# Layer-norm statistics moved from the Vector engine's bn_stats path to Scalar-engine accumulating activations, with separate statistics buffers and semaphores for each of the four norms

A Trainium2 kernel in raw Bass, reviewed for correctness before it was run.

## The reference

~~~python
import numpy as np
import jax
import jax.numpy as jnp
def _softmax(x, axis=-1):
    return jax.nn.softmax(x, axis=axis)
def _gelu(x):
    return jax.nn.gelu(x, approximate=True)
def _silu(x):
    return jax.nn.silu(x)
def _sigmoid(x):
    return jax.nn.sigmoid(x)
def _layernorm(x, axis=-1, eps=1e-05):
    m = jnp.mean(x, axis=axis, keepdims=True)
    v = jnp.var(x, axis=axis, keepdims=True)
    return (x - m) / jnp.sqrt(v + eps)
def _scatter_add(tgt, idx, src, axis=0):
    return tgt.at[idx].add(src)
def _segment_sum(src, seg, n):
    return jax.ops.segment_sum(src, seg, n)
kernel_name = 'mk_macaron_d1_jaxref_r4_499d14'
def setup_inputs(seed: int=0):
    np.random.seed(seed)
    _w = jnp.asarray
    def _L0_attn_setup():
        import jax, jax.numpy as jnp
        import numpy as np
        from jax import lax
        D_MODEL = 256
        D_STATE = 64
        D_CONV = 4
        EXPAND = 2
        D_INNER = D_MODEL * EXPAND
        BATCH = 2
        T = 256
        EPS = 1e-05
        key = jax.random.key(seed)
        ks = jax.random.split(key, 8)
        s = 0.02
        return {'x': jax.random.normal(ks[0], (BATCH, T, D_MODEL), jnp.float32), 'norm_w': jnp.ones((D_MODEL,), jnp.float32), 'norm_b': jnp.zeros((D_MODEL,), jnp.float32), 'Win': jax.random.normal(ks[1], (D_MODEL, 2 * D_INNER), jnp.float32) * s, 'conv_w': jax.random.normal(ks[2], (D_INNER, 1, D_CONV), jnp.float32) * s, 'conv_b': jnp.zeros((D_INNER,), jnp.float32), 'dt_w': jax.random.normal(ks[3], (D_INNER, D_INNER), jnp.float32) * s, 'dt_b': jnp.zeros((D_INNER,), jnp.float32), 'A_log': jnp.broadcast_to(jnp.log(jnp.arange(1, D_STATE + 1, dtype=jnp.float32))[None, :], (D_INNER, D_STATE)).copy(), 'D': jnp.ones((D_INNER,), jnp.float32), 'Bp': jax.random.normal(ks[4], (D_INNER, D_STATE), jnp.float32) * s, 'Cp': jax.random.normal(ks[5], (D_INNER, D_STATE), jnp.float32) * s, 'Wout': jax.random.normal(ks[6], (D_INNER, D_MODEL), jnp.float32) * s}
    _L0_attn_in = _L0_attn_setup()
    def _L0_ffn_setup():
        import jax, jax.numpy as jnp
        import numpy as np
        INT4_QMAX = 7.0
        def simulate_quantize_int4(w):
            scale = jnp.max(jnp.abs(w)) / INT4_QMAX
            q = jnp.clip(jnp.round(w / scale), -8.0, 7.0)
            return q * scale
        key = jax.random.key(seed)
        k_x, k_w, k_bias, k_a, k_b = jax.random.split(key, 5)
        d_in, features, rank = (256, 256, 16)
        x = jax.random.normal(k_x, (4, 2048, d_in), dtype=jnp.float32)
        kernel = jax.random.normal(k_w, (d_in, features), dtype=jnp.float32)
        bias = jax.random.normal(k_bias, (features,), dtype=jnp.float32)
        a = jax.random.normal(k_a, (d_in, rank), dtype=jnp.float32) * (1.0 / np.sqrt(d_in))
        b = jax.random.normal(k_b, (rank, features), dtype=jnp.float32) * 0.01
        return {'x': x, 'kernel': kernel, 'bias': bias, 'a': a, 'b': b}
    _L0_ffn_in = _L0_ffn_setup()
    _d = {'L0_attn_x': _L0_attn_in['x'], 'L0_attn_norm_w': _L0_attn_in['norm_w'], 'L0_attn_norm_b': _L0_attn_in['norm_b'], 'L0_attn_Win': _L0_attn_in['Win'], 'L0_attn_conv_w': _L0_attn_in['conv_w'], 'L0_attn_conv_b': _L0_attn_in['conv_b'], 'L0_attn_dt_w': _L0_attn_in['dt_w'], 'L0_attn_dt_b': _L0_attn_in['dt_b'], 'L0_attn_A_log': _L0_attn_in['A_log'], 'L0_attn_D': _L0_attn_in['D'], 'L0_attn_Bp': _L0_attn_in['Bp'], 'L0_attn_Cp': _L0_attn_in['Cp'], 'L0_attn_Wout': _L0_attn_in['Wout'], 'L0_ffn_kernel': _L0_ffn_in['kernel'], 'L0_ffn_bias': _L0_ffn_in['bias'], 'L0_ffn_a': _L0_ffn_in['a'], 'L0_ffn_b': _L0_ffn_in['b']}
    _x0 = _d['L0_attn_x']
    _d['L0_attn_x'] = jax.random.normal(jax.random.fold_in(jax.random.key(seed), 1), (16, 512, 256), dtype=_x0.dtype)
    del _x0
    return _d
def reference(L0_attn_x, L0_attn_norm_w, L0_attn_norm_b, L0_attn_Win, L0_attn_conv_w, L0_attn_conv_b, L0_attn_dt_w, L0_attn_dt_b, L0_attn_A_log, L0_attn_D, L0_attn_Bp, L0_attn_Cp, L0_attn_Wout, L0_ffn_kernel, L0_ffn_bias, L0_ffn_a, L0_ffn_b):
    def _L0_attn_ref(x, norm_w, norm_b, Win, conv_w, conv_b, dt_w, dt_b, A_log, D, Bp, Cp, Wout):
        import jax, jax.numpy as jnp
        import numpy as np
        from jax import lax
        D_MODEL = 256
        D_STATE = 64
        D_CONV = 4
        EXPAND = 2
        D_INNER = D_MODEL * EXPAND
        BATCH = 2
        T = 256
        EPS = 1e-05
        B_sz, T_len, _ = x.shape
        mu = jnp.mean(x, -1, keepdims=True)
        var = jnp.mean(jnp.square(x - mu), -1, keepdims=True)
        h = (x - mu) * lax.rsqrt(var + EPS) * norm_w + norm_b
        xz = h @ Win
        x_ssm, z = jnp.split(xz, 2, axis=-1)
        xc = jnp.pad(x_ssm, ((0, 0), (D_CONV - 1, 0), (0, 0))).transpose(0, 2, 1)
        xconv = lax.conv_general_dilated(xc, conv_w, (1,), 'VALID', dimension_numbers=('NCH', 'OIH', 'NCH'), feature_group_count=D_INNER)
        x_ssm = jax.nn.silu(xconv.transpose(0, 2, 1) + conv_b)
        dt = jax.nn.softplus(x_ssm @ dt_w + dt_b)
        A = -jnp.exp(A_log)
        Bt = x_ssm @ Bp
        Ct = x_ssm @ Cp
        def step(state, inp):
            x_t, dt_t, B_t, C_t = inp
            dA = jnp.exp(dt_t[:, :, None] * A[None])
            state = state * dA + (dt_t * x_t)[:, :, None] * B_t[:, None, :]
            y_t = jnp.einsum('bds,bs->bd', state, C_t)
            return (state, y_t)
        state0 = jnp.zeros((B_sz, D_INNER, D_STATE), x.dtype)
        xs = (x_ssm.transpose(1, 0, 2), dt.transpose(1, 0, 2), Bt.transpose(1, 0, 2), Ct.transpose(1, 0, 2))
        _, ys = lax.scan(step, state0, xs)
        y = ys.transpose(1, 0, 2)
        y = y + x_ssm * D[None, None, :]
        y = y * jax.nn.silu(z)
        return x + y @ Wout
    def _L0_ffn_ref(x, kernel, bias, a, b):
        import jax, jax.numpy as jnp
        import numpy as np
        INT4_QMAX = 7.0
        def simulate_quantize_int4(w):
            scale = jnp.max(jnp.abs(w)) / INT4_QMAX
            q = jnp.clip(jnp.round(w / scale), -8.0, 7.0)
            return q * scale
        w = simulate_quantize_int4(kernel)
        y = jnp.einsum('bsd,df->bsf', x, w) + bias
        lora = jnp.einsum('bsr,rf->bsf', jnp.einsum('bsd,dr->bsr', x, a), b)
        return y + lora
    x = L0_attn_x
    x = x + 0.5 * _L0_ffn_ref(_layernorm(x, axis=-1), L0_ffn_kernel, L0_ffn_bias, L0_ffn_a, L0_ffn_b)
    x = x + _L0_attn_ref(_layernorm(x, axis=-1), L0_attn_norm_w, L0_attn_norm_b, L0_attn_Win, L0_attn_conv_w, L0_attn_conv_b, L0_attn_dt_w, L0_attn_dt_b, L0_attn_A_log, L0_attn_D, L0_attn_Bp, L0_attn_Cp, L0_attn_Wout)
    x = x + 0.5 * _L0_ffn_ref(_layernorm(x, axis=-1), L0_ffn_kernel, L0_ffn_bias, L0_ffn_a, L0_ffn_b)
    return x
_drawn_inputs = setup_inputs
def setup_inputs(seed=0):
    import zlib
    import numpy as np
    out = dict(_drawn_inputs(seed))
    spreads = {'L0_attn_norm_w': (1.0, 0.6),
     'L0_attn_norm_b': (0.0, 0.8),
     'L0_attn_conv_b': (0.0, 0.8),
     'L0_attn_dt_b': (0.0, 0.8),
     'L0_attn_D': (1.0, 0.6)}
    factors = {'L0_attn_Win': 8.0,
     'L0_attn_conv_w': 8.0,
     'L0_attn_dt_w': 8.0,
     'L0_attn_A_log': 8.0,
     'L0_attn_Bp': 8.0,
     'L0_attn_Cp': 8.0,
     'L0_attn_Wout': 8.0,
     'L0_ffn_a': 8.0,
     'L0_ffn_b': 8.0}
    for name, (base, spread) in spreads.items():
        noise = np.random.default_rng([zlib.crc32(name.encode()), seed]).standard_normal(out[name].shape)
        drawn = base * np.exp(spread * noise) if base else spread * noise
        out[name] = jnp.asarray(drawn.astype(out[name].dtype))
    for name, factor in factors.items():
        out[name] = (out[name] * factor).astype(out[name].dtype)
    return out
~~~

## The kernel before

This version passed the check below.

~~~python
from contextlib import ExitStack
import concourse.bass as bass
from concourse import mybir
P = 128
NB, T, DM = 16, 512, 256
DI, DS, DC = 512, 64, 4
RANK = 16
EPS = 1e-5
QMAX = 7.0
ROUND = 12582912.0
KM, KI, NJ = DM // P, DI // P, T // P
GS = 4
NBLK = DS // GS
GN = NBLK * KI
START = 48
DAR, HR = 2, 4
PAIR = NJ // 2
fp32 = mybir.dt.float32
ALU = mybir.AluOpType
ACT = mybir.ActivationFunctionType
AX = mybir.AxisListType
def at(n):
    return START + n
def begin(nc, counters):
    with nc.Block() as block:
        @block.sync
        def _(sp):
            for s in counters:
                sp.sem_inc(s, START)
def tools(nc, ctx, counters=None):
    def sb(name, shape, dt=fp32):
        return ctx.enter_context(nc.sbuf_tensor(name, shape, dt))
    def pb(name, shape, dt=fp32):
        return ctx.enter_context(nc.psum_tensor(name, shape, dt))
    def sem(name):
        s = ctx.enter_context(nc.semaphore(name))
        if counters is not None:
            counters.append(s)
        return s
    return sb, pb, sem
def constants(nc, sb, pb, sem, w, c):
    wk, aT, lb = sb("wk", [P, KM, DM]), sb("aT", [RANK, DM]), sb("lb", [RANK, DM])
    wabs, wq = sb("wabs", [P, KM, DM]), sb("wq", [P, KM, DM])
    mx, mx1, one, sc, alog = sb("mx", [P, 1]), sb("mx1", [1, 1]), sb("one", [1, P]), sb("sc", [P, 4]), sb("alog", [P, KI, DS])
    biasr = sb("biasr", [1, DM])
    pm, pab = pb("pm", [P, 512]), pb("pab", [P, KM, DM])
    k_small, k_big, k_id, k_abs, k_chain = sem("k_small"), sem("k_big"), sem("k_id"), sem("k_abs"), sem("k_chain")
    k_row, k_col, k_ab, k_one, k_expA, k_d = sem("k_row"), sem("k_col"), sem("k_ab"), sem("k_one"), sem("k_expA"), sem("k_d")
    with nc.Block() as block:
        @block.sync
        def _(sp):
            small = [(wk[:, :, :], w["kernel"].rearrange("(k p) f -> p k f", p=P)), (aT[:, :], w["aT"]), (lb[:, :], w["b"]),
                     (biasr[:, :], w["bias"].rearrange("(o f) -> o f", o=1)),
                     (alog[:, :, :], w["A_log"].rearrange("(k p) s -> p k s", p=P)),
                     (c["conv_w"][:, :, :], w["conv_w"].rearrange("(k p) o j -> p k (o j)", p=P))]
            small += [(c[n][:, :], w[n].rearrange("(k p) -> p k", p=P)) for n in ("conv_b", "dt_b", "D", "norm_w", "norm_b")]
            with nc.allow_non_contiguous_dma(reason="a few KiB, once"):
                for dst, src in small:
                    sp.dma_start(dst, src).then_inc(k_small, 16)
            for dst, src in ((c["Win"][:, :, :], w["Win"].rearrange("(k p) m -> p k m", p=P)),
                             (c["dt_w"][:, :, :], w["dt_w"].rearrange("(k p) m -> p k m", p=P)),
                             (c["bc_w"][:, :, 0:DS], w["Bp"].rearrange("(k p) m -> p k m", p=P)),
                             (c["bc_w"][:, :, DS:2 * DS], w["Cp"].rearrange("(k p) m -> p k m", p=P)),
                             (c["Wout"][:, :, :], w["Wout"].rearrange("(k p) m -> p k m", p=P))):
                sp.dma_start(dst, src).then_inc(k_big, 16)
            sp.wait_ge(k_big, 5 * 16)
            sp.wait_ge(k_small, 11 * 16)
        @block.gpsimd
        def _(pool):
            nc.gpsimd.memset(c["ident"][:, :], 0.0).then_inc(k_id, 1)
            pool.wait_ge(k_id, 1)
            nc.gpsimd.affine_select(out=c["ident"][:, :], in_=c["ident"][:, :], compare_op=ALU.not_equal, fill=1.0,
                                    base=0, pattern=[[-1, P]], channel_multiplier=1).then_inc(k_id, 1)
        @block.scalar
        def _(act):
            act.wait_ge(k_small, 11 * 16)
            nc.scalar.activation(wabs[:, :, :], wk[:, :, :], ACT.Abs).then_inc(k_abs, 1)
            nc.scalar.activation(c["negA"][:, :, :], alog[:, :, :], ACT.Exp).then_inc(k_expA, 1)
        @block.tensor
        def _(pe):
            pe.wait_ge(k_id, 2)
            pe.wait_ge(k_chain, 1)
            nc.tensor.matmul(pm[0:1, 0:P], mx[:, :], c["ident"][:, :], start=True, stop=True).then_inc(k_row, 1)
            pe.wait_ge(k_one, 1)
            pe.wait_ge(k_chain, 2)
            nc.tensor.matmul(pm[:, P:P + 1], one[:, :], mx1[:, :], start=True, stop=True).then_inc(k_col, 1)
            pe.wait_ge(k_small, 11 * 16)
            for k in range(KM):
                nc.tensor.matmul(pab[:, k, :], aT[:, k * P:(k + 1) * P], lb[:, :], start=(k == 0), stop=(k == KM - 1),
                                 skip_group_check=True).then_inc(k_ab, 1)
        @block.vector
        def _(dve):
            n = [0]
            def link(ins):
                n[0] += 1
                ins.then_inc(k_chain, 1)
                dve.wait_ge(k_chain, n[0])
            nc.vector.memset(one[:, :], 1.0).then_inc(k_one, 1)
            dve.wait_ge(k_abs, 1)
            link(nc.vector.reduce_max(mx[:, :], wabs[:, :, :].rearrange("p k f -> p (k f)"), AX.X))
            dve.wait_ge(k_row, 1)
            link(nc.vector.reduce_max(mx1[:, :], pm[0:1, 0:P], AX.X))
            dve.wait_ge(k_col, 1)
            link(nc.vector.tensor_scalar(sc[:, 0:1], pm[:, P:P + 1], 1.0 / QMAX, None, ALU.mult))
            link(nc.vector.reciprocal(sc[:, 1:2], sc[:, 0:1]))
            link(nc.vector.tensor_scalar(sc[:, 2:3], sc[:, 0:1], 0.5, None, ALU.mult))
            link(nc.vector.tensor_scalar(wq[:, :, :], wk[:, :, :], sc[:, 1:2], ROUND, ALU.mult, ALU.add))
            link(nc.vector.tensor_scalar(wabs[:, :, :], wq[:, :, :], ROUND, QMAX, ALU.subtract, ALU.min))
            link(nc.vector.tensor_scalar(wq[:, :, :], wabs[:, :, :], -8.0, sc[:, 2:3], ALU.max, ALU.mult))
            dve.wait_ge(k_ab, KM)
            link(nc.vector.scalar_tensor_tensor(out=c["Wf"][:, :, :], in0=pab[:, :, :], scalar=0.5, in1=wq[:, :, :],
                                                op0=ALU.mult, op1=ALU.add))
            dve.wait_ge(k_small, 11 * 16)
            link(nc.vector.tensor_scalar(c["bias"][:, :], biasr[:, :], 0.5, None, ALU.mult))
            link(nc.vector.tensor_copy(c["ones"][:, :], one[:, :]))
            dve.wait_ge(k_expA, 1)
            link(nc.vector.tensor_scalar(c["negA"][:, :, :], c["negA"][:, :, :], -1.0, None, ALU.mult))
            dve.wait_ge(k_id, 2)
            for k in range(KI):
                for j in range(DC):
                    nc.vector.tensor_scalar(c["taps"][:, k, j, :], c["ident"][:, :], c["conv_w"][:, k, j:j + 1], None, ALU.mult).then_inc(k_d, 1)
            for k in range(KI):
                nc.vector.tensor_scalar(c["diagD"][:, k, :], c["ident"][:, :], c["D"][:, k:k + 1], None, ALU.mult).then_inc(k_d, 1)
def moments(nc, dve, tag, xs, st, mv, rs, count):
    for j in range(NJ):
        last = nc.vector.bn_stats(st[:, j, :], xs[:, j, :])
    last.then_inc(tag, 1)
    dve.wait_ge(tag, at(count + 1))
    nc.vector.memset(rs[:, :], 0.0)
    for j in range(NJ):
        last = nc.vector.bn_aggr(mv[:, j, :], st[:, j, :])
    last.then_inc(tag, 1)
def deviation(nc, act, tag, root, mv, sd, count):
    act.wait_ge(tag, at(count + 2))
    nc.scalar.activation(sd[:, :], mv[:, :, 1], ACT.Sqrt, bias=EPS).then_inc(root, 1)
def normalize(nc, dve, tag, root, xs, out, mv, sd, rs, done, count, seq):
    dve.wait_ge(root, at(seq + 1))
    nc.vector.reciprocal(rs[:, :], sd[:, :]).then_inc(tag, 1)
    dve.wait_ge(tag, at(count + 3))
    for j in range(NJ):
        last = nc.vector.tensor_scalar(out[:, j, :], xs[:, j, :], mv[:, j, 0:1], rs[:, j:j + 1], ALU.subtract, ALU.mult)
    last.then_inc(done, 1)
def layers(nc, sb, pb, sem, counters, c, dram):
    X, X1, XA = sb("X", [P, NJ, DM]), sb("X1", [P, NJ, DM]), sb("XA", [P, NJ, DM])
    X2 = sb("X2", [P, NJ, DM])
    XN, XNT = sb("XN", [P, NJ, DM]), sb("XNT", [P, KM, T])
    st, mv, sd, rs = sb("st", [P, NJ, 6]), sb("mv", [P, NJ, 2]), sb("sd", [P, NJ]), sb("rs", [P, NJ])
    cst, cmv, csd, crs = sb("cst", [P, NJ, 6]), sb("cmv", [P, NJ, 2]), sb("csd", [P, NJ]), sb("crs", [P, NJ])
    hT, U = sb("hT", [P, KM, T]), sb("U", [P, KI, T])
    xs = sb("xs", [P, 2, DC - 1 + T])
    zo, BC = sb("zo", [P, 2, T]), sb("BC", [P, T])
    absv, ev, lnv, ev1, relu = (sb(n, [P, T]) for n in ("absv", "ev", "lnv", "ev1", "relu"))
    dto, duo = sb("dto", [P, T]), sb("duo", [P, T])
    DT, DU, ZL = sb("DT", [P, KI, T]), sb("DU", [P, KI, T]), sb("ZL", [P, 2, T])
    Bb, Cb = sb("Bb", [P, 2, GS, T]), sb("Cb", [P, 2, GS, T])
    dA, H = sb("dA", [P, DAR, GS, T]), sb("H", [P, HR, GS, T])
    YG = sb("YG", [P, KI, T])
    Y = [pb(f"Y{k}", [P, T]) for k in range(KI)]
    pUB = pb("pUB", [P, 2, T])
    pP = pb("pP", [P, T])
    pA = pb("pA", [P, 2, DM])
    x_in, x1_done, r_done, r_st, h_out = sem("x_in"), sem("x1_done"), sem("r_done"), sem("r_st"), sem("h_out")
    ln1, ln2, ln3, root1, root2, root3, n1, n2, n3 = (sem(n) for n in ("ln1", "ln2", "ln3", "root1", "root2", "root3", "n1", "n2", "n3"))
    t1, t1_out, ffn1, t2 = sem("t1"), sem("t1_out"), sem("ffn1"), sem("t2")
    r_in, y_mm, x2_done, lnc, rootc, nc_done = sem("r_in"), sem("y_mm"), sem("x2_done"), sem("lnc"), sem("rootc"), sem("nc_done")
    tc, tc_out, ffnc, o_done, o_st = sem("tc"), sem("tc_out"), sem("ffnc"), sem("o_done"), sem("o_st")
    zero, mm_x, mm_z, mm_bc, mm_dt = sem("zero"), sem("mm_x"), sem("mm_z"), sem("mm_bc"), sem("mm_dt")
    xs_out, conv, u_done, z_done, bc_out = sem("xs_out"), sem("conv"), sem("u_done"), sem("z_done"), sem("bc_out")
    abs_done, relu_done, exp_done, ln_done, one_done = sem("abs_done"), sem("relu_done"), sem("exp_done"), sem("ln_done"), sem("one_done")
    soft1, soft2, dt_done, du_done = sem("soft1"), sem("soft2"), sem("dt_done"), sem("du_done")
    z_st, bc_st, dt_st, du_st = [sem(f"z_st{i}") for i in range(2)], sem("bc_st"), sem("dt_st"), sem("du_st")
    z_in, du_in = [sem(f"z_in{i}") for i in range(2)], [sem(f"du_in{k}") for k in range(KI)]
    bc_in = [sem(f"bc_in{i}") for i in range(2)]
    decay, forced, state_done, times_c, summed, skip, gated = (sem(n) for n in ("decay", "forced", "state_done", "times_c", "summed", "skip", "gated"))
    def tile_of(d, b, k):
        return dram[d][bass.ds(b, 1), k * P:(k + 1) * P, :].rearrange("o p t -> p (o t)")
    def tokens_of(d, b):
        return dram[d][bass.ds(b, 1)].rearrange("o (j p) d -> p (o j) d", p=P)
    def ffns(b):
        return min(b + 2, NB) if isinstance(b, int) else b + 2
    def steps(engine, step):
        step(-2, False, False, False, True)
        step(-1, False, False, True, True)
        step(0, True, False, True, True)
        with engine.Fori(1, NB - 2) as b:
            step(b, True, True, True, True)
        step(NB - 2, True, True, True, False)
        step(NB - 1, True, True, False, False)
        step(NB, False, True, False, False)
    begin(nc, counters)
    with nc.Block() as block:
        @block.sync
        def _(sp):
            def load_block(b, blk):
                for dst, lo in ((Bb, 0), (Cb, DS)):
                    src = dram["bc"][bass.ds(b, 1), lo + GS * blk:lo + GS * (blk + 1), :].rearrange("o s t -> o (s t)")
                    sp.dma_start(dst[:, blk % 2].rearrange("p s t -> p (s t)"), src.to_broadcast([P, GS * T])).then_inc(bc_in[blk % 2], 16)
            def load_z(b, k):
                sp.wait_ge(gated, at(KI * b + k - 1))
                sp.wait_ge(z_st[k % 2], at(16 * (2 * b + k // 2 + 1)))
                sp.dma_start(ZL[:, k % 2, :], tile_of("z", b, k)).then_inc(z_in[k % 2], 16)
            def load_du(b, k):
                sp.wait_ge(state_done, at(GS * (GN * b - KI + k + 1)))
                sp.wait_ge(dt_st, at(16 * (KI * b + k + 1)))
                sp.wait_ge(du_st, at(16 * (KI * b + k + 1)))
                sp.dma_start(DT[:, k, :], tile_of("dt", b, k)).then_inc(du_in[k], 16)
                sp.dma_start(DU[:, k, :], tile_of("du", b, k)).then_inc(du_in[k], 16)
            def store_z(q, m):
                sp.wait_ge(z_done, at(KI * q + m + 1))
                sp.dma_start(tile_of("z", q, m), zo[:, m % 2, :]).then_inc(z_st[m % 2], 16)
            def store_du(q, m):
                sp.wait_ge(dt_done, at(KI * q + m + 1))
                sp.dma_start(tile_of("dt", q, m), dto[:, :]).then_inc(dt_st, 16)
                sp.wait_ge(du_done, at(KI * q + m + 1))
                sp.dma_start(tile_of("du", q, m), duo[:, :]).then_inc(du_st, 16)
            def step(b, scan, close, proj, ffn):
                c_, q, a = b - 1, b + 1, b + 2
                for n in range(GN):
                    blk, k = n // KI, n % KI
                    if scan and k == 0 and blk < NBLK - 1:
                        sp.wait_ge(summed, at(GN * b + n))
                        load_block(b, blk + 1)
                    if close and n == 0:
                        sp.wait_ge(o_st, at(16 * c_))
                    if close and n < 2:
                        load_z(c_, 2 + n)
                    if close and n == 2:
                        sp.wait_ge(r_st, at(16 * c_ + 16))
                        sp.dma_start(X2[:, :, :], tokens_of("r", c_)).then_inc(r_in, 16)
                    if proj and n in (21, 23, 25, 27):
                        store_z(q, (n - 21) // 2)
                    if ffn and n == 5:
                        sp.wait_ge(x1_done, at(2 * a))
                        sp.dma_start(X[:, :, :], tokens_of("x", a)).then_inc(x_in, 16)
                    if scan and n in (28, 29):
                        load_z(b, n - 28)
                    if close and n == 30:
                        sp.wait_ge(o_done, at(2 * c_ + 2))
                        sp.dma_start(tokens_of("out", c_), X2[:, :, :]).then_inc(o_st, 16)
                    if proj and n == 32:
                        sp.wait_ge(bc_out, at(q + 1))
                        sp.dma_start(dram["bc"][bass.ds(q, 1)].rearrange("o p t -> p (o t)"), BC[:, :]).then_inc(bc_st, 16)
                    if proj and n in (35, 41, 47, 53):
                        store_du(q, (n - 35) // 6)
                    if ffn and n == 50:
                        sp.wait_ge(r_done, at(a + 1))
                        sp.dma_start(tokens_of("r", a), X1[:, :, :]).then_inc(r_st, 16)
                    if proj and n == GN - KI:
                        sp.wait_ge(summed, at(GN * q - KI))
                        sp.wait_ge(bc_st, at(16 * q + 16))
                        load_block(q, 0)
                    if proj and n >= GN - KI:
                        load_du(q, k)
            steps(sp, step)
            sp.wait_ge(o_st, at(16 * NB))
        @block.scalar
        def _(act):
            def take_xs(q, m):
                act.wait_ge(mm_x, at(KI * q + m + 1))
                act.wait_ge(conv, at(KI * q + m - 1))
                nc.scalar.activation(xs[:, m % 2, DC - 1:], pP[:, :], ACT.Copy).then_inc(xs_out, 1)
            def silu_u(q, m):
                act.wait_ge(conv, at(KI * q + m + 1))
                act.wait_ge(mm_dt, at(KI * q))
                act.wait_ge(du_done, at(KI * q))
                act.wait_ge(skip, at(KI * q))
                nc.scalar.activation(U[:, m, :], pP[:, :], ACT.Silu, bias=c["conv_b"][:, m:m + 1]).then_inc(u_done, 1)
            def silu_z(q, m):
                act.wait_ge(mm_z, at(KI * q + m + 1))
                act.wait_ge(z_st[m % 2], at(16 * (2 * q + m // 2)))
                nc.scalar.activation(zo[:, m % 2, :], pP[:, :], ACT.Silu).then_inc(z_done, 1)
            def softplus(q, m):
                n = KI * q + m
                v = pP[:, :]
                act.wait_ge(mm_dt, at(n + 1))
                act.wait_ge(dt_done, at(n))
                act.wait_ge(exp_done, at(n))
                nc.scalar.activation(absv[:, :], v, ACT.Abs, bias=c["dt_b"][:, m:m + 1]).then_inc(abs_done, 1)
                nc.scalar.activation(relu[:, :], v, ACT.Relu, bias=c["dt_b"][:, m:m + 1]).then_inc(relu_done, 1)
                act.wait_ge(abs_done, at(n + 1))
                nc.scalar.activation(ev[:, :], absv[:, :], ACT.Exp, scale=-1.0).then_inc(exp_done, 1)
                act.wait_ge(exp_done, at(n + 1))
                nc.scalar.activation(lnv[:, :], ev[:, :], ACT.Ln, bias=1.0).then_inc(ln_done, 1)
                nc.scalar.activation(ev1[:, :], ev[:, :], ACT.Copy, bias=1.0).then_inc(one_done, 1)
            def step(b, scan, close, proj, ffn):
                c_, q, a = b - 1, b + 1, b + 2
                for n in range(GN):
                    blk, k = n // KI, n % KI
                    if scan:
                        if blk == 0:
                            act.wait_ge(du_in[k], at(32 * b + 32))
                        act.wait_ge(state_done, at(GS * (GN * b + n + 1 - DAR)))
                        for j in range(GS):
                            last = nc.scalar.activation(dA[:, n % DAR, j, :], DT[:, k, :], ACT.Exp,
                                                        scale=c["negA"][:, k, GS * blk + j:GS * blk + j + 1])
                        last.then_inc(decay, 1)
                    if proj and n in (4, 6, 12, 14):
                        take_xs(q, (4, 6, 12, 14).index(n))
                    if proj and n in (8, 10, 16, 18):
                        silu_u(q, (8, 10, 16, 18).index(n))
                    if close and n == 15:
                        deviation(nc, act, lnc, rootc, cmv, csd, 3 * c_)
                    if close and n in (20, 23):
                        i = (n - 20) // 3
                        act.wait_ge(tc, at(2 * c_ + i + 1))
                        nc.scalar.activation(XNT[:, :, i * PAIR * P:(i + 1) * PAIR * P], pA[:, :, :], ACT.Copy).then_inc(tc_out, 1)
                    if proj and n in (20, 22, 24, 26):
                        silu_z(q, (n - 20) // 2)
                    if ffn and n == 21:
                        deviation(nc, act, ln1, root1, mv, sd, 3 * a)
                    if proj and n == 28:
                        act.wait_ge(mm_bc, at(q + 1))
                        act.wait_ge(bc_st, at(16 * q))
                        nc.scalar.activation(BC[:, :], pP[:, :], ACT.Copy).then_inc(bc_out, 1)
                    if proj and n in (31, 37, 43, 49):
                        softplus(q, (n - 31) // 6)
                    if ffn and n in (32, 35):
                        i = (n - 32) // 3
                        act.wait_ge(t1, at(2 * a + i + 1))
                        nc.scalar.activation(XNT[:, :, i * PAIR * P:(i + 1) * PAIR * P], pA[:, :, :], ACT.Copy).then_inc(t1_out, 1)
                    if ffn and n == 44:
                        deviation(nc, act, ln2, root2, mv, sd, 3 * a)
                    if ffn and n == 50:
                        deviation(nc, act, ln3, root3, mv, sd, 3 * a)
                    if ffn and n in (55, 58):
                        i = (n - 55) // 3
                        act.wait_ge(t2, at(2 * a + i + 1))
                        for k_ in range(KM):
                            last = nc.scalar.activation(hT[:, k_, i * PAIR * P:(i + 1) * PAIR * P], pA[:, k_, :], ACT.Identity,
                                                        scale=c["norm_w"][:, k_:k_ + 1], bias=c["norm_b"][:, k_:k_ + 1])
                        last.then_inc(h_out, 1)
            act.wait_ge(zero, at(1))
            steps(act, step)
        @block.vector
        def _(dve):
            def step(b, scan, close, proj, ffn):
                c_, q, a = b - 1, b + 1, b + 2
                for n in range(GN):
                    blk, k = n // KI, n % KI
                    if close and blk == 0:
                        dve.wait_ge(summed, at(GN * c_ + GN - KI + k + 1))
                        dve.wait_ge(z_in[k % 2], at(16 * (2 * c_ + k // 2 + 1)))
                        dve.wait_ge(y_mm, at(2 * c_))
                        nc.vector.tensor_tensor(YG[:, k, :], Y[k][:, :], ZL[:, k % 2, :], ALU.mult).then_inc(gated, 1)
                    if scan:
                        h = H[:, n % HR]
                        if blk == 0:
                            dve.wait_ge(du_in[k], at(32 * b + 32))
                        if k == 0:
                            dve.wait_ge(bc_in[blk % 2], at(32 * (b * (NBLK // 2) + blk // 2 + 1)))
                        dve.wait_ge(summed, at(GN * b + n + 1 - HR))
                        s = GS * (GN * b + n)
                        for j in range(0, GS, 2):
                            for i in range(j, j + 2):
                                dve.wait_ge(state_done, at(s + i - 1))
                                nc.vector.tensor_tensor(pUB[:, i % 2, :], Bb[:, blk % 2, i, :], DU[:, k, :], ALU.mult).then_inc(forced, 1)
                            if j == 0:
                                dve.wait_ge(decay, at(GN * b + n + 1))
                            for i in range(j, j + 2):
                                dve.wait_ge(forced, at(s + i + 1))
                                nc.vector.tensor_tensor_scan(h[:, i, :], dA[:, n % DAR, i, :], pUB[:, i % 2, :], 0.0,
                                                             ALU.mult, ALU.add).then_inc(state_done, 1)
                    if close and n in (8, 11):
                        i = (n - 8) // 3
                        dve.wait_ge(r_in, at(16 * c_ + 16))
                        dve.wait_ge(y_mm, at(2 * c_ + i + 1))
                        nc.vector.tensor_tensor(X2[:, 2 * i:2 * i + 2, :], X2[:, 2 * i:2 * i + 2, :], pA[:, :, :], ALU.add).then_inc(x2_done, 1)
                    if close and n == 12:
                        dve.wait_ge(x2_done, at(2 * c_ + 2))
                        dve.wait_ge(nc_done, at(c_))
                        moments(nc, dve, lnc, X2, cst, cmv, crs, 3 * c_)
                    if close and n == 16:
                        dve.wait_ge(t2, at(2 * ffns(b)))
                        normalize(nc, dve, lnc, rootc, X2, XN, cmv, csd, crs, nc_done, 3 * c_, c_)
                    if close and n in (25, 28):
                        i = (n - 25) // 3
                        dve.wait_ge(ffnc, at(2 * c_ + i + 1))
                        nc.vector.tensor_tensor(X2[:, 2 * i:2 * i + 2, :], X2[:, 2 * i:2 * i + 2, :], pA[:, :, :], ALU.add).then_inc(o_done, 1)
                    if ffn and n == 18:
                        dve.wait_ge(x_in, at(16 * a + 16))
                        dve.wait_ge(n3, at(a))
                        moments(nc, dve, ln1, X, st, mv, rs, 3 * a)
                    if proj and n in (32, 38, 44, 50):
                        m = KI * q + (n - 32) // 6
                        dve.wait_ge(one_done, at(m + 1))
                        nc.vector.scalar_tensor_tensor(out=ev1[:, :], in0=ev1[:, :], scalar=-1.0, in1=ev[:, :],
                                                       op0=ALU.add, op1=ALU.subtract).then_inc(soft1, 1)
                    if ffn and n == 22:
                        dve.wait_ge(tc, at(2 * a - 4))
                        dve.wait_ge(t2, at(2 * a))
                        normalize(nc, dve, ln1, root1, X, XN, mv, sd, rs, n1, 3 * a, a)
                    if ffn and n in (37, 40):
                        i = (n - 37) // 3
                        dve.wait_ge(ffn1, at(2 * a + i + 1))
                        dve.wait_ge(r_st, at(16 * a))
                        nc.vector.tensor_tensor(X1[:, 2 * i:2 * i + 2, :], X[:, 2 * i:2 * i + 2, :], pA[:, :, :], ALU.add).then_inc(x1_done, 1)
                    if ffn and n == 41:
                        dve.wait_ge(x1_done, at(2 * a + 2))
                        dve.wait_ge(n1, at(a + 1))
                        moments(nc, dve, ln2, X1, st, mv, rs, 3 * a)
                    if ffn and n == 46:
                        dve.wait_ge(r_done, at(a))
                        normalize(nc, dve, ln2, root2, X1, XA, mv, sd, rs, n2, 3 * a, a)
                    if ffn and n == 47:
                        dve.wait_ge(n2, at(a + 1))
                        moments(nc, dve, ln3, XA, st, mv, rs, 3 * a)
                    if ffn and n == 52:
                        dve.wait_ge(t1, at(2 * a + 2))
                        normalize(nc, dve, ln3, root3, XA, XN, mv, sd, rs, n3, 3 * a, a)
            nc.vector.memset(xs[:, :, 0:DC - 1], 0.0).then_inc(zero, 1)
            dve.wait_ge(zero, at(1))
            steps(dve, step)
        @block.gpsimd
        def _(pool):
            def step(b, scan, close, proj, ffn):
                q, a = b + 1, b + 2
                for n in range(GN):
                    blk, h = n // KI, H[:, n % HR]
                    if scan:
                        for j in range(0, GS, 2):
                            pool.wait_ge(state_done, at(GS * (GN * b + n) + j + 2))
                            nc.gpsimd.tensor_tensor(h[:, j:j + 2, :], h[:, j:j + 2, :], Cb[:, blk % 2, j:j + 2, :], ALU.mult).then_inc(times_c, 1)
                    if proj and n in (33, 39, 45, 51):
                        m = (n - 33) // 6
                        s = KI * q + m
                        pool.wait_ge(soft1, at(s + 1))
                        pool.wait_ge(ln_done, at(s + 1))
                        nc.gpsimd.tensor_tensor(lnv[:, :], lnv[:, :], ev1[:, :], ALU.subtract).then_inc(soft2, 1)
                        pool.wait_ge(soft2, at(s + 1))
                        pool.wait_ge(relu_done, at(s + 1))
                        pool.wait_ge(dt_st, at(16 * s))
                        nc.gpsimd.tensor_tensor(dto[:, :], lnv[:, :], relu[:, :], ALU.add).then_inc(dt_done, 1)
                        pool.wait_ge(dt_done, at(s + 1))
                        pool.wait_ge(du_st, at(16 * s))
                        nc.gpsimd.tensor_tensor(duo[:, :], dto[:, :], U[:, m, :], ALU.mult).then_inc(du_done, 1)
                    if ffn and n == 48:
                        pool.wait_ge(n2, at(a + 1))
                        nc.gpsimd.tensor_tensor(X1[:, :, :], X1[:, :, :], XA[:, :, :], ALU.add).then_inc(r_done, 1)
            steps(pool, step)
        @block.tensor
        def _(pe):
            def project(q, m, col, done):
                for k in range(KM):
                    last = nc.tensor.matmul(pP[:, :], c["Win"][:, k, col + m * P:col + (m + 1) * P], hT[:, k, :],
                                            start=(k == 0), stop=(k == KM - 1))
                last.then_inc(done, 1)
            def convolve(q, m):
                pe.wait_ge(xs_out, at(KI * q + m + 1))
                for j in range(DC):
                    last = nc.tensor.matmul(pP[:, :], c["taps"][:, m, j, :], xs[:, m % 2, j:j + T], start=(j == 0), stop=(j == DC - 1))
                last.then_inc(conv, 1)
            def project_u(weight, m, done):
                for k in range(KI):
                    last = nc.tensor.matmul(pP[:, :], weight[:, k, m * P:(m + 1) * P], U[:, k, :],
                                            start=(k == 0), stop=(k == KI - 1))
                last.then_inc(done, 1)
            def transpose(i, done):
                for j in range(PAIR):
                    for k in range(KM):
                        last = nc.tensor.transpose(pA[:, k, j * P:(j + 1) * P], XN[:, i * PAIR + j, k * P:(k + 1) * P], c["ident"][:, :])
                last.then_inc(done, 1)
            def feed_forward(i, done):
                for j in range(PAIR):
                    lo = (i * PAIR + j) * P
                    nc.tensor.matmul(pA[:, j, :], c["ones"][:, :], c["bias"][:, :], start=True, stop=False)
                    for k in range(KM):
                        last = nc.tensor.matmul(pA[:, j, :], XNT[:, k, lo:lo + P], c["Wf"][:, k, :], start=False, stop=(k == KM - 1))
                last.then_inc(done, 1)
            def step(b, scan, close, proj, ffn):
                c_, q, a = b - 1, b + 1, b + 2
                for n in range(GN):
                    blk, k = n // KI, n % KI
                    if scan and blk == 0:
                        pe.wait_ge(u_done, at(KI * b + k + 1))
                        pe.wait_ge(gated, at(KI * b - KI + k + 1))
                        nc.tensor.matmul(Y[k][:, :], c["diagD"][:, k, :], U[:, k, :], start=True, stop=False).then_inc(skip, 1)
                    if scan:
                        for j in range(GS):
                            if j % 2 == 0:
                                pe.wait_ge(times_c, at(2 * (GN * b + n) + j // 2 + 1))
                            last = nc.tensor.matmul(Y[k][:, :], c["ident"][:, :], H[:, n % HR, j, :],
                                                    start=False, stop=(blk == NBLK - 1 and j == GS - 1))
                        last.then_inc(summed, 1)
                    if proj and n in (0, 2, 8, 10):
                        m = (0, 2, 8, 10).index(n)
                        if m == 0:
                            pe.wait_ge(h_out, at(2 * q + 2))
                            pe.wait_ge(relu_done, at(KI * q))
                        pe.wait_ge(xs_out, at(KI * q + m))
                        pe.wait_ge(u_done, at(KI * q + (m if m == 2 else 0)))
                        project(q, m, 0, mm_x)
                    if proj and n in (4, 6, 12, 14):
                        m = (4, 6, 12, 14).index(n)
                        pe.wait_ge(xs_out, at(KI * q + (m // 2) * 2 + 2))
                        pe.wait_ge(u_done, at(KI * q + m))
                        convolve(q, m)
                    if proj and n in (16, 18, 20, 22):
                        m = (n - 16) // 2
                        pe.wait_ge(u_done, at(KI * q + KI))
                        pe.wait_ge(z_done, at(KI * q + m))
                        project(q, m, DI, mm_z)
                    if proj and n == 24:
                        pe.wait_ge(u_done, at(KI * q + KI))
                        pe.wait_ge(z_done, at(KI * q + KI))
                        project_u(c["bc_w"], 0, mm_bc)
                    if proj and n in (27, 32, 38, 44):
                        m = (27, 32, 38, 44).index(n)
                        pe.wait_ge(bc_out, at(q + 1))
                        pe.wait_ge(relu_done, at(KI * q + m))
                        project_u(c["dt_w"], m, mm_dt)
                    if close and n in (5, 8):
                        i = (n - 5) // 3
                        pe.wait_ge(gated, at(KI * c_ + KI))
                        pe.wait_ge(h_out, at(2 * ffns(b)))
                        pe.wait_ge(x2_done, at(2 * c_ + i))
                        for j in range(PAIR):
                            for k_ in range(KI):
                                last = nc.tensor.matmul(pA[:, j, :], YG[:, k_, (i * PAIR + j) * P:(i * PAIR + j + 1) * P],
                                                        c["Wout"][:, k_, :], start=(k_ == 0), stop=(k_ == KI - 1))
                        last.then_inc(y_mm, 1)
                    if close and n in (16, 19):
                        i = (n - 16) // 3
                        pe.wait_ge(nc_done, at(c_ + 1))
                        pe.wait_ge(x2_done, at(2 * c_ + 2))
                        pe.wait_ge(tc_out, at(2 * c_ + i))
                        transpose(i, tc)
                    if close and n in (22, 25):
                        i = (n - 22) // 3
                        pe.wait_ge(tc_out, at(2 * c_ + 2))
                        pe.wait_ge(o_done, at(2 * c_ + i))
                        feed_forward(i, ffnc)
                    if ffn and n in (28, 31):
                        i = (n - 28) // 3
                        pe.wait_ge(n1, at(a + 1))
                        pe.wait_ge(h_out, at(2 * a))
                        pe.wait_ge(o_done, at(2 * a - 4))
                        pe.wait_ge(t1_out, at(2 * a + i))
                        transpose(i, t1)
                    if ffn and n in (34, 37):
                        i = (n - 34) // 3
                        pe.wait_ge(t1_out, at(2 * a + 2))
                        pe.wait_ge(x1_done, at(2 * a + i))
                        feed_forward(i, ffn1)
                    if ffn and n in (50, 53):
                        i = (n - 50) // 3
                        pe.wait_ge(n3, at(a + 1))
                        pe.wait_ge(x1_done, at(2 * a + 2))
                        pe.wait_ge(h_out, at(2 * a + i))
                        transpose(i, t2)
            steps(pe, step)
def macaron(nc, w, out):
    dram = {"x": w["x"], "out": out}
    for name, shape in (("r", [NB, T, DM]), ("z", [NB, DI, T]), ("dt", [NB, DI, T]), ("du", [NB, DI, T]), ("bc", [NB, 2 * DS, T])):
        dram[name] = nc.dram_tensor("scratch_" + name, shape, fp32).ap()
    with ExitStack() as ctx:
        sb, _, _ = tools(nc, ctx)
        c = {n: sb("w_" + n, s) for n, s in (
            ("ident", [P, P]), ("taps", [P, KI, DC, P]), ("diagD", [P, KI, P]), ("negA", [P, KI, DS]), ("Wf", [P, KM, DM]), ("bias", [1, DM]), ("ones", [1, P]),
            ("conv_w", [P, KI, DC]), ("conv_b", [P, KI]), ("dt_b", [P, KI]), ("D", [P, KI]), ("norm_w", [P, KM]), ("norm_b", [P, KM]),
            ("Wout", [P, KI, DM]), ("Win", [P, KM, 2 * DI]), ("dt_w", [P, KI, DI]), ("bc_w", [P, KI, 2 * DS]))}
        with ExitStack() as own:
            constants(nc, *tools(nc, own), w, c)
        with ExitStack() as own:
            counters = []
            sb, pb, sem = tools(nc, own, counters)
            layers(nc, sb, pb, sem, counters, c, dram)
def kernel(**inputs):
    import numpy as np
    import concourse.bacc as bacc
    from concourse.bass_utils import run_bass_kernel_spmd
    given = {n.split("_", 2)[2] if not n.endswith("kernel") else "kernel": np.asarray(a) for n, a in inputs.items()}
    given["aT"] = given.pop("a").T
    nc = bacc.Bacc("TRN2", target_bir_lowering=False, num_devices=1)
    arrays, w = {}, {}
    for n, a in given.items():
        arrays["in_" + n] = np.ascontiguousarray(a)
        w[n] = nc.dram_tensor("in_" + n, a.shape, mybir.dt.from_np(a.dtype), kind="ExternalInput").ap()
    out = nc.dram_tensor("out", (NB, T, DM), fp32, kind="ExternalOutput").ap()
    macaron(nc, w, out)
    r = run_bass_kernel_spmd(nc, [arrays], core_ids=[0])
    return r.results[0]["out"]
~~~

## The change

The change takes the mean and variance work of all four layer norms off the Vector engine, which also runs the state scan, and gives it to the Scalar engine. A `Copy` scaled by -1/DM accumulates the negated mean, a `Square` biased by it accumulates the squared deviations, and a `Sqrt` folds in 1/DM and EPS. The Vector engine keeps only the reciprocal and the final `(x + mean) * rs`. Each norm now owns its mean, var, sd and rs, so the norms no longer wait on one another for shared statistics.

~~~diff
--- before.py
+++ after.py
@@ -120,33 +120,32 @@
                 for j in range(DC):
                     nc.vector.tensor_scalar(c["taps"][:, k, j, :], c["ident"][:, :], c["conv_w"][:, k, j:j + 1], None, ALU.mult).then_inc(k_d, 1)
             for k in range(KI):
                 nc.vector.tensor_scalar(c["diagD"][:, k, :], c["ident"][:, :], c["D"][:, k:k + 1], None, ALU.mult).then_inc(k_d, 1)
-def moments(nc, dve, tag, xs, st, mv, rs, count):
+def moments(nc, act, tag, root, x, junk, mean, var, sd, seq):
+    act.wait_ge(root, at(seq))
     for j in range(NJ):
-        last = nc.vector.bn_stats(st[:, j, :], xs[:, j, :])
+        last = nc.scalar.activation(junk[:, j, :], x[:, j, :], ACT.Copy, scale=-1.0 / DM, accum_out=mean[:, j:j + 1])
     last.then_inc(tag, 1)
-    dve.wait_ge(tag, at(count + 1))
-    nc.vector.memset(rs[:, :], 0.0)
+    act.wait_ge(tag, at(2 * seq + 1))
     for j in range(NJ):
-        last = nc.vector.bn_aggr(mv[:, j, :], st[:, j, :])
+        last = nc.scalar.activation(junk[:, j, :], x[:, j, :], ACT.Square, bias=mean[:, j:j + 1], accum_out=var[:, j:j + 1])
     last.then_inc(tag, 1)
-def deviation(nc, act, tag, root, mv, sd, count):
-    act.wait_ge(tag, at(count + 2))
-    nc.scalar.activation(sd[:, :], mv[:, :, 1], ACT.Sqrt, bias=EPS).then_inc(root, 1)
-def normalize(nc, dve, tag, root, xs, out, mv, sd, rs, done, count, seq):
+    act.wait_ge(tag, at(2 * seq + 2))
+    nc.scalar.activation(sd[:, :], var[:, :], ACT.Sqrt, scale=1.0 / DM, bias=EPS).then_inc(root, 1)
+def normalize(nc, dve, root, flip, x, out, mean, sd, rs, done, seq):
     dve.wait_ge(root, at(seq + 1))
-    nc.vector.reciprocal(rs[:, :], sd[:, :]).then_inc(tag, 1)
-    dve.wait_ge(tag, at(count + 3))
+    nc.vector.reciprocal(rs[:, :], sd[:, :]).then_inc(flip, 1)
+    dve.wait_ge(flip, at(seq + 1))
     for j in range(NJ):
-        last = nc.vector.tensor_scalar(out[:, j, :], xs[:, j, :], mv[:, j, 0:1], rs[:, j:j + 1], ALU.subtract, ALU.mult)
+        last = nc.vector.tensor_scalar(out[:, j, :], x[:, j, :], mean[:, j:j + 1], rs[:, j:j + 1], ALU.add, ALU.mult)
     last.then_inc(done, 1)
 def layers(nc, sb, pb, sem, counters, c, dram):
     X, X1, XA = sb("X", [P, NJ, DM]), sb("X1", [P, NJ, DM]), sb("XA", [P, NJ, DM])
     X2 = sb("X2", [P, NJ, DM])
     XN, XNT = sb("XN", [P, NJ, DM]), sb("XNT", [P, KM, T])
-    st, mv, sd, rs = sb("st", [P, NJ, 6]), sb("mv", [P, NJ, 2]), sb("sd", [P, NJ]), sb("rs", [P, NJ])
-    cst, cmv, csd, crs = sb("cst", [P, NJ, 6]), sb("cmv", [P, NJ, 2]), sb("csd", [P, NJ]), sb("crs", [P, NJ])
+    junk = sb("junk", [P, NJ, DM], mybir.dt.bfloat16)
+    norm1, norm2, norm3, normc = ([sb(f"{what}{i}", [P, NJ]) for what in ("mean", "var", "sd", "rs")] for i in ("1", "2", "3", "c"))
     hT, U = sb("hT", [P, KM, T]), sb("U", [P, KI, T])
     xs = sb("xs", [P, 2, DC - 1 + T])
     zo, BC = sb("zo", [P, 2, T]), sb("BC", [P, T])
     absv, ev, lnv, ev1, relu = (sb(n, [P, T]) for n in ("absv", "ev", "lnv", "ev1", "relu"))
@@ -159,11 +158,12 @@
     pUB = pb("pUB", [P, 2, T])
     pP = pb("pP", [P, T])
     pA = pb("pA", [P, 2, DM])
     x_in, x1_done, r_done, r_st, h_out = sem("x_in"), sem("x1_done"), sem("r_done"), sem("r_st"), sem("h_out")
-    ln1, ln2, ln3, root1, root2, root3, n1, n2, n3 = (sem(n) for n in ("ln1", "ln2", "ln3", "root1", "root2", "root3", "n1", "n2", "n3"))
+    (ln1, root1, flip1, n1), (ln2, root2, flip2, n2), (ln3, root3, flip3, n3), (lnc, rootc, flipc, nc_done) = (
+        [sem(f"{what}{i}") for what in ("ln", "root", "flip", "n")] for i in ("1", "2", "3", "c"))
     t1, t1_out, ffn1, t2 = sem("t1"), sem("t1_out"), sem("ffn1"), sem("t2")
-    r_in, y_mm, x2_done, lnc, rootc, nc_done = sem("r_in"), sem("y_mm"), sem("x2_done"), sem("lnc"), sem("rootc"), sem("nc_done")
+    r_in, y_mm, x2_done = sem("r_in"), sem("y_mm"), sem("x2_done")
     tc, tc_out, ffnc, o_done, o_st = sem("tc"), sem("tc_out"), sem("ffnc"), sem("o_done"), sem("o_st")
     zero, mm_x, mm_z, mm_bc, mm_dt = sem("zero"), sem("mm_x"), sem("mm_z"), sem("mm_bc"), sem("mm_dt")
     xs_out, conv, u_done, z_done, bc_out = sem("xs_out"), sem("conv"), sem("u_done"), sem("z_done"), sem("bc_out")
     abs_done, relu_done, exp_done, ln_done, one_done = sem("abs_done"), sem("relu_done"), sem("exp_done"), sem("ln_done"), sem("one_done")
@@ -298,17 +298,23 @@
                         take_xs(q, (4, 6, 12, 14).index(n))
                     if proj and n in (8, 10, 16, 18):
                         silu_u(q, (8, 10, 16, 18).index(n))
                     if close and n == 15:
-                        deviation(nc, act, lnc, rootc, cmv, csd, 3 * c_)
+                        act.wait_ge(x2_done, at(2 * c_ + 2))
+                        act.wait_ge(nc_done, at(c_))
+                        mean, var, sd, _ = normc
+                        moments(nc, act, lnc, rootc, X2, junk, mean, var, sd, c_)
                     if close and n in (20, 23):
                         i = (n - 20) // 3
                         act.wait_ge(tc, at(2 * c_ + i + 1))
                         nc.scalar.activation(XNT[:, :, i * PAIR * P:(i + 1) * PAIR * P], pA[:, :, :], ACT.Copy).then_inc(tc_out, 1)
                     if proj and n in (20, 22, 24, 26):
                         silu_z(q, (n - 20) // 2)
                     if ffn and n == 21:
-                        deviation(nc, act, ln1, root1, mv, sd, 3 * a)
+                        act.wait_ge(x_in, at(16 * a + 16))
+                        act.wait_ge(n1, at(a))
+                        mean, var, sd, _ = norm1
+                        moments(nc, act, ln1, root1, X, junk, mean, var, sd, a)
                     if proj and n == 28:
                         act.wait_ge(mm_bc, at(q + 1))
                         act.wait_ge(bc_st, at(16 * q))
                         nc.scalar.activation(BC[:, :], pP[:, :], ACT.Copy).then_inc(bc_out, 1)
@@ -318,11 +324,17 @@
                         i = (n - 32) // 3
                         act.wait_ge(t1, at(2 * a + i + 1))
                         nc.scalar.activation(XNT[:, :, i * PAIR * P:(i + 1) * PAIR * P], pA[:, :, :], ACT.Copy).then_inc(t1_out, 1)
                     if ffn and n == 44:
-                        deviation(nc, act, ln2, root2, mv, sd, 3 * a)
+                        act.wait_ge(x1_done, at(2 * a + 2))
+                        act.wait_ge(n2, at(a))
+                        mean, var, sd, _ = norm2
+                        moments(nc, act, ln2, root2, X1, junk, mean, var, sd, a)
                     if ffn and n == 50:
-                        deviation(nc, act, ln3, root3, mv, sd, 3 * a)
+                        act.wait_ge(n2, at(a + 1))
+                        act.wait_ge(n3, at(a))
+                        mean, var, sd, _ = norm3
+                        moments(nc, act, ln3, root3, XA, junk, mean, var, sd, a)
                     if ffn and n in (55, 58):
                         i = (n - 55) // 3
                         act.wait_ge(t2, at(2 * a + i + 1))
                         for k_ in range(KM):
@@ -364,50 +376,39 @@
                         i = (n - 8) // 3
                         dve.wait_ge(r_in, at(16 * c_ + 16))
                         dve.wait_ge(y_mm, at(2 * c_ + i + 1))
                         nc.vector.tensor_tensor(X2[:, 2 * i:2 * i + 2, :], X2[:, 2 * i:2 * i + 2, :], pA[:, :, :], ALU.add).then_inc(x2_done, 1)
-                    if close and n == 12:
-                        dve.wait_ge(x2_done, at(2 * c_ + 2))
-                        dve.wait_ge(nc_done, at(c_))
-                        moments(nc, dve, lnc, X2, cst, cmv, crs, 3 * c_)
                     if close and n == 16:
                         dve.wait_ge(t2, at(2 * ffns(b)))
-                        normalize(nc, dve, lnc, rootc, X2, XN, cmv, csd, crs, nc_done, 3 * c_, c_)
+                        mean, _, sd, rs = normc
+                        normalize(nc, dve, rootc, flipc, X2, XN, mean, sd, rs, nc_done, c_)
                     if close and n in (25, 28):
                         i = (n - 25) // 3
                         dve.wait_ge(ffnc, at(2 * c_ + i + 1))
                         nc.vector.tensor_tensor(X2[:, 2 * i:2 * i + 2, :], X2[:, 2 * i:2 * i + 2, :], pA[:, :, :], ALU.add).then_inc(o_done, 1)
-                    if ffn and n == 18:
-                        dve.wait_ge(x_in, at(16 * a + 16))
-                        dve.wait_ge(n3, at(a))
-                        moments(nc, dve, ln1, X, st, mv, rs, 3 * a)
                     if proj and n in (32, 38, 44, 50):
                         m = KI * q + (n - 32) // 6
                         dve.wait_ge(one_done, at(m + 1))
                         nc.vector.scalar_tensor_tensor(out=ev1[:, :], in0=ev1[:, :], scalar=-1.0, in1=ev[:, :],
                                                        op0=ALU.add, op1=ALU.subtract).then_inc(soft1, 1)
                     if ffn and n == 22:
                         dve.wait_ge(tc, at(2 * a - 4))
                         dve.wait_ge(t2, at(2 * a))
-                        normalize(nc, dve, ln1, root1, X, XN, mv, sd, rs, n1, 3 * a, a)
+                        mean, _, sd, rs = norm1
+                        normalize(nc, dve, root1, flip1, X, XN, mean, sd, rs, n1, a)
                     if ffn and n in (37, 40):
                         i = (n - 37) // 3
                         dve.wait_ge(ffn1, at(2 * a + i + 1))
                         dve.wait_ge(r_st, at(16 * a))
                         nc.vector.tensor_tensor(X1[:, 2 * i:2 * i + 2, :], X[:, 2 * i:2 * i + 2, :], pA[:, :, :], ALU.add).then_inc(x1_done, 1)
-                    if ffn and n == 41:
-                        dve.wait_ge(x1_done, at(2 * a + 2))
-                        dve.wait_ge(n1, at(a + 1))
-                        moments(nc, dve, ln2, X1, st, mv, rs, 3 * a)
                     if ffn and n == 46:
                         dve.wait_ge(r_done, at(a))
-                        normalize(nc, dve, ln2, root2, X1, XA, mv, sd, rs, n2, 3 * a, a)
-                    if ffn and n == 47:
-                        dve.wait_ge(n2, at(a + 1))
-                        moments(nc, dve, ln3, XA, st, mv, rs, 3 * a)
+                        mean, _, sd, rs = norm2
+                        normalize(nc, dve, root2, flip2, X1, XA, mean, sd, rs, n2, a)
                     if ffn and n == 52:
                         dve.wait_ge(t1, at(2 * a + 2))
-                        normalize(nc, dve, ln3, root3, XA, XN, mv, sd, rs, n3, 3 * a, a)
+                        mean, _, sd, rs = norm3
+                        normalize(nc, dve, root3, flip3, XA, XN, mean, sd, rs, n3, a)
             nc.vector.memset(xs[:, :, 0:DC - 1], 0.0).then_inc(zero, 1)
             dve.wait_ge(zero, at(1))
             steps(dve, step)
         @block.gpsimd
~~~

## The check

The check is the build for the chip, then a run in the instruction-level simulator with its race detector on. The run must end, and the outputs must be finite and agree with the reference within bounds. The ways it can end:

A. it passes
B. a data race: two accesses to the same memory (SBUF, PSUM or DRAM) that nothing orders, a PSUM bank conflict among them
C. a semaphore race: a wait that different increments can meet, or an increment or clear that is not ordered with a wait and can change what the wait sees
D. deadlock or hang: instructions wait on each other for ever, whether the build finds the cycle, the simulator stops, or the run times out
E. NaN or inf turns up in an output or on the way
F. wrong values: finite, but they differ from the reference by more than the check allows
G. a read of memory that was never written or still holds another tile's data, or an access out of bounds
H. the build refuses the kernel: no space, an operand or instruction that the hardware rules do not allow, or a check of the builder such as low-precision accumulation
I. the chip stops the program with an error

## The review, before the run

**Arithmetic.** `scale=-1.0 / DM` with `accum_out=mean` gives minus the mean. `Square` with `bias=mean` sums (x-mu)^2. `Sqrt` with `scale=1.0 / DM, bias=EPS` gives sqrt(var+eps). `normalize` uses `ALU.add, ALU.mult`, which matches the sign. The bf16 `junk` is never read. The Trainium skill (ScalarE activation tables) says the accumulator adds the fp32 results, so bf16 output does not coarsen the statistics. Each `accum_out` column is wholly written before it is read.

**Statistics buffers inside `moments`.** The Square pass reads `mean` only after `act.wait_ge(tag, at(2 * seq + 1))`. `Sqrt` reads `var` only after `at(2 * seq + 2)`. The Trainium skill (VectorE: DVE Perf Modes) records stale reads of a ScalarE accumulator output without such a wait; here the waits exist. One increment on the last of four activations relies on in-order completion, as `decay` already did.

**`junk`, shared by four norms.** Only the Scalar engine writes it. Copy and Square are split by the first tag wait. One call's Square pass is finished before the next call's Copy, by the second.

**Reuse on the next trip.** `root >= at(seq)` protects `var` from the previous `Sqrt`. The waits on `n1`, `n2`, `n3` at `at(a)` and on `nc_done` at `at(c_)` protect `mean` and `sd` from the previous normalize. `rs` is rewritten by DVE after `root >= at(seq + 1)`. The Scalar engine raised that only after seeing the previous normalize finish, so the order carries through.

**Vector-engine waits that were removed.**
- `x_in`, `x1_done`, `n2` and `x2_done` are now waited on by the Scalar engine before `moments`, and reach DVE through `root`.
- The old `n3 >= at(a)` also kept XA from being overwritten. At n=22 DVE waits `t2 >= at(2 * a)`, and the Tensor engine waited for `n3` before those transposes, so the write at n=46 stays ordered.

**Data tiles now read by the Scalar engine.**
- X is reloaded after `x1_done >= at(2 * a)`, which follows `root1`.
- X1 is changed by gpsimd after `n2 >= at(a + 1)`, which follows `root2`.
- XA is rewritten a trip later, after `root3`.
- X2 is changed at n=25, after `rootc`.

**Counts.** Each norm runs 16 times. `ln*` rises by 2 per call, `root*`, `flip*` and `n*` by 1, matching `2*seq+2` and `seq+1`. The new semaphores pass through `counters`, so all start at 48. Each has a single incrementing engine.

**Deadlock.**
- Scalar n=15 waits for DVE n=11, n=44 for DVE n=40, and n=50 for DVE n=46.
- DVE n=16, 22, 46 and 52 wait for Scalar n=15, 21, 44 and 50.
- The decay issued at n already needs DVE through n-2, so these waits point backwards. DVE at n=52 needs decay 52, which follows Scalar n=50 without a cycle.
- The steps without scan (-2 and -1) keep the same order, as does step NB, which has no scan either.

**PSUM.** `moments` touches none, so there is no new bank pairing.

**SBUF space, the place that deserves the least trust.**
- The weights take 38016 bytes per partition. The layer tensors without statistics or `junk` take 172056, together 210072.
- `junk` adds 2048 and sixteen [P, 4] tensors add 256, for 212376.
- The Trainium skill (SBUF — State Buffer) leaves about 208 KiB, so a few hundred bytes remain.
- With every tensor rounded to 32 bytes the sum is 212736, which still fits, by roughly a hundred bytes. Rounding to 64 would give 213440 and fail.
- An fp32 `junk` would not fit; the bf16 one does under the likely rounding.

**Builder rules.** `Copy` with a float operand and `Sqrt` with `bias=EPS` were already accepted. `Square` takes a [P, 1] fp32 bias, and the accumulator outputs are fp32. A new combination is `Copy` with `accum_out`, which looks ordinary.

A 0.80, B 0.05, C 0.01, D 0.02, E 0.01, F 0.02, G 0.01, H 0.07, I 0.01.

Forecast: A

## The result

The version passed the check.

## Why

The run ended, raised no race and agreed with the reference. The explanations below come from reading the code; no run with a part left out is shown, so the effect of each slip is not run.

**Inside `moments`.** Four Copies write `mean`, and four Squares read it as their bias. `act.wait_ge(tag, at(2 * seq + 1))` stands between them, and `at(2 * seq + 2)` stands before `Sqrt` reads `var`. Both waits are on one engine. Without the first, the Squares could read an old `mean`. The same two waits order the writes to `junk`, both within a call and between the four norms that share it.

**From one trip to the next.** `act.wait_ge(root, at(seq))` orders the new statistics after the previous `Sqrt`. The call-site waits `n1 >= at(a)`, `nc_done >= at(c_)`, `n2 >= at(a)` and `n3 >= at(a)` order the new `mean` and `sd` after the Vector engine's last reads. At `seq` 0 all of these equal START, 48, which `begin` has set. Had a call site copied the wait for `n2 >= at(a + 1)` onto the norm that itself produces `n2`, that norm would wait for its own result.

**Waits that left the Vector engine.** `x_in`, `x1_done`, `x2_done` and the `n2` before the third norm now stand on the Scalar engine, and `root` carries them on to `normalize`. The removed `n3 >= at(a)` is replaced for XA: the Vector engine waits `t2 >= at(2 * a)` at n=22, and the Tensor engine issued those transposes only after `n3 >= at(a)`. XA is written later, at n=46. The removed `n1 >= at(a + 1)` before the second norm guarded the shared `st`, `mv` and `rs`, which are gone. The tiles are protected as well: X, X1 and X2 change or reload only after a signal that follows the matching `root`.

**Counts.** The steps give a = 0 to 15 (-2, -1, 0 and the loop's 1 to 13) and c_ = 0 to 15. Each `ln` rises by 2 a call and each `root`, `flip` and `n` by 1, as the waits assume.

**No cycle.** The decay for n needs states through n-2. Scalar n=15, 44 and 50 wait for Vector n=11, 40 and 46, which are earlier. Vector n=16, 22, 46 and 52 wait for Scalar n=15, 21, 44 and 50. The Tensor engine at n=50 does wait forward, for `n3` from Vector n=52. The scan at n=52 needs `summed` only through step 48, and the Tensor engine has already given 50 by then. It has other forward waits, such as n=53 for `h_out` from Scalar n=55, which the change leaves as they were.

**Numbers.** The scale -1/DM makes `mean` the negated mean, the Square's bias adds it, and `normalize` uses `ALU.add`. Keeping the old `ALU.subtract` would have added the mean to x instead of taking it away, and given wrong values.

**Space.** The listed tensors come to 212376 bytes a partition, against the review's figure of about 208 KiB. An fp32 `junk` would add 2048 and exceed that figure.

The pass does not settle how the builder rounds small tensors, how many bytes remain, or whether the accumulator sums before or after the bf16 rounding of `junk`. The bounds are not shown, so the pass alone does not tell which.

## On a chip

A simulator pass leaves open the speed of the move, since the Scalar engine now runs nine activations a norm and nothing shown is timed. It also leaves open how closely the chip's `Sqrt` and accumulator match the simulated ones; the activation-table page the review cites measured fp32 accumulation on trn2 for the functions tested, but this kernel's run on a chip is not shown.

## The review in hindsight

The forecast was A, and the version passed. The deciding step was following the waits that the Vector engine lost, though the review does not name the removed `n1 >= at(a + 1)`. The review saw that "The old `n3 >= at(a)` also kept XA from being overwritten" and found the replacement path through `t2`; dropping that wait was the least obvious ordering change. It also closed the same-engine hazards in `moments` by naming the two tag waits, and it worked the space out to a few hundred bytes instead of assuming that a new buffer fits.

One argument was thinner than it looks. "so these waits point backwards" covers the Scalar and Vector pairs, but the Tensor engine at n=50 waits forward for `n3` from Vector n=52. The H ring's depth decides that this is safe: HR of 4 asks for `summed` through step 48, and step 50 is already summed. The old version had the same forward wait, and the conclusion stood. "The steps without scan (-2 and -1) keep the same order" was stated without a trace.

## What to carry to other kernels

When work moves from one engine to another, list every wait the old engine loses and find, for each buffer that wait protected, the chain of semaphores that still orders the accesses. Inside the moved code, put a wait between an accumulator output and the same engine's next read of it, since program order alone has been measured to give stale values. Count a new scratch buffer against the SBUF left, and where a wait points forward, check it against the depth of the ring it depends on.
